# A change to a kernel

A Trainium2 kernel in Tile. Each change is traced through the code before it is run; then its result is given, and at the end why.

## The inputs

From the reference program:

~~~python
kernel_name = 'mk_adj_resnorm_d2_adj_512_b98d68'
def setup_inputs(seed: int = 0):
    np.random.seed(seed)
    _w = jnp.asarray
    def _rec_inputs():
        import jax
        import jax.numpy as jnp
        _gk = jax.random.key(seed)
        x = -0.0002928 + 1 * jax.random.normal(jax.random.fold_in(_gk, 1), (32, 512, 512), jnp.float32)
        _a = jax.random.bernoulli(jax.random.fold_in(_gk, 2), 0.0625, (512, 512))
        _a = jnp.logical_or(_a, jnp.swapaxes(_a, -1, -2))
        _a = jnp.logical_or(_a, jnp.eye(512, dtype=bool))
        _af = _a.astype(jnp.float32)
        adj = _af
        return x, adj
    x, adj = _rec_inputs()
    def _L0_gnn_setup():
        import jax, jax.numpy as jnp
        import numpy as np
        B, N, D = (4, 2048, 512)
        H, HD = (8, 64)
        key = jax.random.key(seed)
        ks = jax.random.split(key, 6)
        x = jax.random.normal(ks[0], (B, N, D), dtype=jnp.float32)
        adj = (jax.random.uniform(ks[1], (N, N)) < 0.1).astype(jnp.float32)
        adj = jnp.maximum(adj, jnp.eye(N, dtype=jnp.float32))
        s = 0.02
        Wq = jax.random.normal(ks[2], (D, H * HD), dtype=jnp.float32) * s
        Wk = jax.random.normal(ks[3], (D, H * HD), dtype=jnp.float32) * s
        Wv = jax.random.normal(ks[4], (D, H * HD), dtype=jnp.float32) * s
        bq = jnp.zeros((H * HD,), dtype=jnp.float32)
        bk = jnp.zeros((H * HD,), dtype=jnp.float32)
        bv = jnp.zeros((H * HD,), dtype=jnp.float32)
        return {'x': x, 'adj': adj, 'Wq': Wq, 'bq': bq, 'Wk': Wk, 'bk': bk, 'Wv': Wv, 'bv': bv}
    _L0_gnn_all = _L0_gnn_setup()
    _L0_gnn_in = {k: v for k, v in _L0_gnn_all.items() if k in ('Wq', 'bq', 'Wk', 'bk', 'Wv', 'bv', )}
    del _L0_gnn_all
    def _L1_gnn_setup():
        import jax, jax.numpy as jnp
        import numpy as np
        B, N, D, O = (8, 4096, 512, 512)
        key = jax.random.key(seed)
        k1, k2, k3, k4 = jax.random.split(key, 4)
        x = jax.random.normal(k1, (B, N, D), dtype=jnp.float32)
        adj = jax.random.uniform(k2, (N, N), dtype=jnp.float32)
        weight = jax.random.normal(k3, (D, O), dtype=jnp.float32) * 0.02
        bias = jax.random.normal(k4, (O,), dtype=jnp.float32) * 0.02
        return {'x': x, 'adj': adj, 'weight': weight, 'bias': bias}
    _L1_gnn_all = _L1_gnn_setup()
    _L1_gnn_in = {k: v for k, v in _L1_gnn_all.items() if k in ('weight', 'bias', )}
    del _L1_gnn_all
    return {
        "x": x,
        "adj": adj,
        "L0_gnn_Wq": _L0_gnn_in["Wq"],
        "L0_gnn_bq": _L0_gnn_in["bq"],
        "L0_gnn_Wk": _L0_gnn_in["Wk"],
        "L0_gnn_bk": _L0_gnn_in["bk"],
        "L0_gnn_Wv": _L0_gnn_in["Wv"],
        "L0_gnn_bv": _L0_gnn_in["bv"],
        "L1_gnn_weight": _L1_gnn_in["weight"],
        "L1_gnn_bias": _L1_gnn_in["bias"],
    }
~~~

## The kernel

This version passes the check below.

~~~python
from contextlib import ExitStack
import concourse.bass as bass
import concourse.tile as tile
from concourse import mybir
from concourse.masks import make_identity
from concourse._compat import with_exitstack
FP = mybir.dt.float32
FR = mybir.dt.float32r
I32 = mybir.dt.int32
U8 = mybir.dt.uint8
AF = mybir.ActivationFunctionType
ALU = mybir.AluOpType
AX = mybir.AxisListType
EPS = 1e-5
NEG = -1.0e9
P = 128
HD = 64
EPSILON = 2.0 ** -12
SHRINK = 1.0 - 2.0 ** -13
SQ = 32
TURNS = 6
GROUP = 4
BOUND = 1.0e20
def load_row(nc, pool, v, name):
    t = pool.tile([P, v.shape[0]], FP, name=name)
    nc.sync.dma_start(t, bass.AP(tensor=v.tensor, offset=v.offset, ap=[[0, P], [1, v.shape[0]]]))
    return t
def load_col(nc, pool, v, name):
    t = pool.tile([P, v.shape[0] // P], FP, name=name)
    nc.sync.dma_start(t, v.rearrange("(c p) -> p c", p=P))
    return t
def load_weight(pool, w, name, queue):
    t = pool.tile([P, w.shape[0] // P, w.shape[1]], FP, name=name)
    queue.dma_start(t, w.rearrange("(c p) f -> p c f", p=P))
    return t
@with_exitstack
def general_kernel(ctx: ExitStack, tc, x, adj, Wq, bq, Wk, bk, Wv, bv, W1, b1, out):
    nc = tc.nc
    B, N, D = x.shape
    H = Wq.shape[1] // HD
    NB, DB = N // P, D // P
    root = float(HD) ** 0.5
    consts = ctx.enter_context(tc.tile_pool(name="g_consts", bufs=1))
    work = ctx.enter_context(tc.tile_pool(name="g_work", bufs=1))
    psum = ctx.enter_context(tc.tile_pool(name="g_psum", bufs=1, space=bass.MemoryType.PSUM))
    ident = consts.tile([P, P], FP, name="g_ident")
    make_identity(nc, ident)
    eps = consts.tile([P, 1], FP, name="g_eps")
    nc.gpsimd.memset(eps, EPS)
    wq = load_weight(consts, Wq, "g_wq", nc.scalar)
    wk = load_weight(consts, Wk, "g_wk", nc.sync)
    wv = load_weight(consts, Wv, "g_wv", nc.scalar)
    w1 = load_weight(consts, W1, "g_w1", nc.scalar)
    bq_c = load_col(nc, consts, bq, "g_bq")
    bk_c = load_col(nc, consts, bk, "g_bk")
    bv_r = load_row(nc, consts, bv, "g_bv")
    b1_r = load_row(nc, consts, b1, "g_b1")
    adj_s = consts.tile([P, NB, N], FP, name="g_adj")
    nc.sync.dma_start(adj_s, adj.rearrange("(c p) m -> p c m", p=P))
    mask = consts.tile([P, NB, N], FP, name="g_mask")
    nc.vector.tensor_scalar(mask, adj_s, 0.0, NEG * root, op0=ALU.is_equal, op1=ALU.mult)
    def transpose(dst, src):
        for c in range(NB):
            pt = psum.tile([P, NB, P], FP, name="g_pt")
            for m in range(NB):
                nc.tensor.transpose(pt[:, m, :], src[:, c, m * P:(m + 1) * P], ident)
            nc.vector.tensor_copy(dst[:, :, c * P:(c + 1) * P], pt)
    def product(dst, left, right, bias=None, col=None):
        for r in range(NB):
            pm = psum.tile([P, N], FP, name="g_pm")
            for d in range(DB):
                nc.tensor.matmul(pm, left[:, d, r * P:(r + 1) * P], right[:, d, :],
                                 start=(d == 0), stop=(d == DB - 1))
            if bias is not None:
                nc.vector.tensor_add(dst[:, r, :], pm, bias)
            elif col is not None:
                nc.vector.tensor_scalar(dst[:, r, :], pm, col[:, r:r + 1], None, op0=ALU.add)
            else:
                nc.vector.tensor_copy(dst[:, r, :], pm)
    def norm(rows):
        stat = work.tile([P, NB, 2], FP, name="g_stat")
        for c in range(NB):
            st = work.tile([P, nc.vector.BN_STATS_DIM], FP, name="g_bnst")
            nc.vector.bn_stats(st, rows[:, c, :])
            nc.vector.bn_aggr(stat[:, c, :], st)
        rstd = work.tile([P, NB], FP, name="g_rstd")
        nc.scalar.activation(rstd, stat[:, :, 1], AF.Sqrt, bias=eps)
        nc.vector.reciprocal(rstd, rstd)
        for c in range(NB):
            nc.vector.tensor_scalar(rows[:, c, :], rows[:, c, :], stat[:, c, 0:1], rstd[:, c:c + 1],
                                    op0=ALU.subtract, op1=ALU.mult)
    adjT = consts.tile([P, NB, N], FP, name="g_adjT")
    transpose(adjT, adj_s)
    with tc.For_i(0, B, 1) as b:
        rows = work.tile([P, NB, D], FP, name="g_x")
        nc.sync.dma_start(rows, x[bass.ds(b, 1)].rearrange("o (c p) d -> p (o c) d", p=P))
        flip = work.tile([P, NB, N], FP, name="g_flip")
        transpose(flip, rows)
        q = work.tile([P, NB, N], FP, name="g_q")
        k = work.tile([P, NB, N], FP, name="g_k")
        v = work.tile([P, NB, D], FP, name="g_v")
        product(q, wq, flip, col=bq_c)
        product(k, wk, flip, col=bk_c)
        product(v, flip, wv, bias=bv_r)
        for c in range(NB):
            for h in range(H):
                lanes, hp = slice((h % 2) * HD, (h % 2 + 1) * HD), h // 2
                ps = psum.tile([P, N], FP, name="g_ps")
                nc.tensor.matmul(ps, q[lanes, hp, c * P:(c + 1) * P], k[lanes, hp, :], start=True, stop=True)
                neg = work.tile([P, N], FP, name="g_neg")
                nmax = work.tile([P, 1], FP, name="g_nmax")
                total = work.tile([P, 1], FP, name="g_sum")
                nc.vector.tensor_tensor_reduce(neg, ps, mask[:, c, :], scale=-1.0 / root, scalar=3.0e38,
                                               op0=ALU.add, op1=ALU.min, accum_out=nmax)
                e = work.tile([P, 1, N], FP, name="g_e")
                nc.scalar.activation(e[:, 0, :], neg, AF.Exp, bias=nmax, scale=-1.0, accum_out=total)
                pt = psum.tile([P, NB, P], FP, name="g_pt")
                for j in range(NB):
                    nc.tensor.transpose(pt[:, j, :], e[:, 0, j * P:(j + 1) * P], ident)
                et = work.tile([P, NB, P], FP, name="g_et")
                nc.vector.tensor_copy(et, pt)
                po = psum.tile([P, HD], FP, name="g_po")
                for j in range(NB):
                    nc.tensor.matmul(po, et[:, j, :], v[:, j, h * HD:(h + 1) * HD],
                                     start=(j == 0), stop=(j == NB - 1))
                nc.vector.reciprocal(total, total)
                att = work.tile([P, HD], FP, name="g_att")
                nc.vector.tensor_scalar(att, po, total, None, op0=ALU.mult)
                row = rows[:, c, h * HD:(h + 1) * HD]
                nc.vector.tensor_add(row, row, att)
        norm(rows)
        y = work.tile([P, NB, N], FP, name="g_flip")
        product(y, rows, adjT)
        for c in range(NB):
            nc.vector.tensor_add(rows[:, c, :], rows[:, c, :], b1_r)
        z = work.tile([P, NB, D], FP, name="g_v")
        product(z, y, w1)
        nc.vector.tensor_add(rows, rows, z)
        norm(rows)
        nc.sync.dma_start(out[bass.ds(b, 1)].rearrange("o (c p) d -> p (o c) d", p=P), rows)
def gnn_resnorm_kernel(tc, *args):
    nc = tc.nc
    with tc.tile_pool(name="verdict", bufs=1) as keep:
        verdict = keep.tile([1, 1], I32, name="verdict")
        fast_kernel(tc, verdict, *args)
        amiss = nc.values_load(verdict[0:1, 0:1], min_val=0, max_val=1,
                               skip_runtime_bounds_check_because="it is a comparison's result, 0 or 1")
        with tc.If(amiss > 0):
            general_kernel(tc, *args)
HIGH, REST, BOTH = 0, 1, 2
@with_exitstack
def fast_kernel(ctx: ExitStack, tc, verdict, x, adj, Wq, bq, Wk, bk, Wv, bv, W1, b1, out):
    nc = tc.nc
    B, N, D = x.shape
    H = Wq.shape[1] // HD
    HP = H // 2
    NB = N // P
    DB = D // P
    assert N == 512 and D == 512 and H * HD == D and B > 3
    root = float(HD) ** 0.5
    consts = ctx.enter_context(tc.tile_pool(name="consts", bufs=1))
    work = ctx.enter_context(tc.tile_pool(name="work", bufs=2))
    psum = ctx.enter_context(tc.tile_pool(name="psum", bufs=1, space=bass.MemoryType.PSUM))
    passing = ctx.enter_context(tc.tile_pool(name="passing", bufs=2, space=bass.MemoryType.DRAM))
    ctx.enter_context(tc.manual_schedule())
    def bank(*shape):
        return psum.tile([P, *shape], FP, name="bank", tag="bank", bufs=8)
    def plain(t):
        return t.bitcast(FP)
    X, IN = {}, {}
    def rows_tile(b):
        if b == B - 1:
            return work.tile([P, NB, D], FP, name="xlast", tag="wv", bufs=1)
        return work.tile([P, NB, D], FP, name="xs", bufs=2)
    def load(b):
        X[b] = rows_tile(b)
        nc.sync.dma_start(X[b], x[b].rearrange("(c p) d -> p c d", p=P))
    def load_block(b, c):
        IN[b, c] = work.tile([P, D], FP, name="xin", tag="turn", bufs=TURNS)
        (nc.scalar if c % 2 else nc.sync).dma_start(IN[b, c], x[b, c * P:(c + 1) * P, :])
    def load_squares(b, d):
        if b < B:
            IN[b, d] = work.tile([P, N // SQ, SQ], FP, name="xin", tag="turn", bufs=TURNS)
            place_squares(IN[b, d], x[b], d)
    def place_squares(t, rows, d):
        for i in range(P // SQ):
            cols = rows[:, d * P + i * SQ:d * P + (i + 1) * SQ]
            nc.sync.dma_start(t[i * SQ:(i + 1) * SQ, :, :], cols.rearrange("(j r) f -> r j f", r=SQ))
    RAW = {}
    def load_raw(which, w, m):
        if m % 2 == 0:
            RAW[which, m // 2] = work.tile([P, 2, DB, P], FP, name="e", bufs=8)
        nc.sync.dma_start(RAW[which, m // 2][:, m % 2, :, :],
                          w[:, m * P:(m + 1) * P].rearrange("(c p) f -> p c f", p=P))
    def load_halves(which, w, name, bufs):
        for i in range(2):
            RAW[which, i] = work.tile([P, 2, D], FP, name=name, bufs=bufs)
            nc.sync.dma_start(RAW[which, i], w[2 * i * P:2 * (i + 1) * P, :].rearrange("(c p) f -> p c f", p=P))
    load_block(0, 0)
    load_raw("q", Wq, 0)
    for c in range(1, NB):
        load_block(0, c)
    load_raw("k", Wk, 0)
    bq_c = load_col(nc, consts, bq, "bq_c")
    bk_c = load_col(nc, consts, bk, "bk_c")
    for m in range(1, DB):
        load_raw("q", Wq, m)
        load_raw("k", Wk, m)
    adj_s = work.tile([P, NB, N // SQ, SQ], FP, name="xs", bufs=2)
    for c in range(NB):
        place_squares(adj_s[:, c, :, :], adj, c)
    load_halves("v", Wv, "e", 8)
    bv_r = load_row(nc, consts, bv, "bv_r")
    ident = consts.tile([P, P], FP, name="ident")
    make_identity(nc, ident)
    ones = consts.tile([P, 1], FP, name="ones")
    nc.gpsimd.memset(ones, 1.0)
    eps = consts.tile([P, 1], FP, name="eps")
    nc.gpsimd.memset(eps, EPS)
    zero = consts.tile([P, 1], FP, name="zero")
    nc.gpsimd.memset(zero, 0.0)
    watched = consts.tile([P, 2, NB, GROUP], FP, name="watched")
    nc.gpsimd.memset(watched, 0.0)
    adjT = work.tile([P, NB, N], FR, name="adjT", bufs=1)
    inexact = consts.tile([P, NB], FP, name="inexact")
    gap = consts.tile([P, NB, N], U8, name="gap")
    def adjacency(c):
        turned = work.tile([P, N], FP, name="attT")
        nc.vector.transpose(turned, adj_s[:, c, :, :].rearrange("p j f -> p (j f)"))
        nc.scalar.activation(adjT[:, c, :], turned, AF.Copy)
        nc.vector.tensor_scalar(gap[:, c, :], turned, 0.0, None, op0=ALU.is_equal)
    def look_for_low_half(c):
        kept = work.tile([P, N], FR, name="kept", tag="turn", bufs=TURNS)
        squares = adj_s[:, c, :, :].rearrange("p j f -> p (j f)")
        nc.scalar.activation(kept, squares, AF.Copy)
        cut = work.tile([P, N], FP, name="attT")
        nc.vector.tensor_tensor(cut, squares, plain(kept), op=ALU.not_equal)
        nc.vector.tensor_reduce(inexact[:, c:c + 1], cut, axis=AX.X, op=ALU.add)
    XT, QT, KT, V = {}, {}, {}, {}
    PAIRS = GROUP // 2
    def split_high(high, a):
        nc.scalar.activation(high, a, AF.Copy, scale=EPSILON * SHRINK)
    def split_rest(rest, high, a):
        nc.vector.scalar_tensor_tensor(rest, plain(high), -1.0 / EPSILON, a, op0=ALU.mult, op1=ALU.add)
    def split_both(both, high, rest, engine=nc.gpsimd):
        engine.tensor_sub(both, plain(high), plain(rest))
    def split_weight(high, rest, w):
        nc.scalar.activation(high, w, AF.Copy, scale=SHRINK / EPSILON)
        nc.vector.scalar_tensor_tensor(rest, w, 1.0 / EPSILON, plain(high), op0=ALU.mult, op1=ALU.subtract)
    def both_of_weight(both, high, rest):
        nc.vector.scalar_tensor_tensor(both, plain(high), -EPSILON, plain(rest), op0=ALU.mult, op1=ALU.add)
    def both_of_weight_beside(both, rest, w):
        temp = work.tile([P, N], FR, name="temp", tag="turn", bufs=TURNS)
        nc.scalar.activation(temp, w, AF.Copy, scale=SHRINK)
        nc.gpsimd.tensor_sub(both, plain(rest), plain(temp))
    def factors():
        return [work.tile([P, DB, N], FR, name=f"factors{f}", bufs=1) for f in (HIGH, REST, BOTH)]
    def x_transpose(c):
        if c == 0:
            XT[0] = factors()
        pt = bank(DB, P)
        for d in range(DB):
            nc.tensor.transpose(pt[:, d, :], IN[0, c][:, d * P:(d + 1) * P], ident)
        high, rest = (XT[0][f][:, :, c * P:(c + 1) * P] for f in (HIGH, REST))
        split_high(high, pt)
        split_rest(rest, high, pt)
    def x_both(c, engine):
        split_both(*(XT[0][f][:, :, c * P:(c + 1) * P] for f in (BOTH, HIGH, REST)), engine)
    TURN = {}
    def turn_squares(b, d):
        TURN[b, d] = work.tile([P, N], FP, name="turn", bufs=TURNS)
        nc.vector.transpose(TURN[b, d], IN.pop((b, d)).rearrange("p j f -> p (j f)"))
    def split_x(b, d):
        if d == 0:
            XT[b] = factors()
        high, rest, both = (XT[b][f][:, d, :] for f in range(3))
        a = TURN.pop((b, d))
        split_high(high, a)
        split_rest(rest, high, a)
        split_both(both, high, rest)
    def turns(b):
        return [(turn_squares, b, d) for d in range(DB)] if b < B else []
    def splits_of_x(b):
        return [(split_x, b, d) for d in range(DB)] if b < B else []
    SEQUENCE = [(which, m) for m in range(DB) for which in "qk"]
    CHUNK, KEPT = {}, {}
    AHEAD = 3
    MADE = {}
    def chunk():
        return work.tile([P, 3, DB, P], FR, name="stream", bufs=AHEAD)
    def make_chunk(n):
        which, m = SEQUENCE[n]
        if n < DB:
            made = early[:, n, :, :, :]
        elif n < DB + AHEAD:
            made = chunk()
        else:
            made = work.tile([P, 3, DB, P], FR, name="last_chunk", tag="xs", bufs=2)
        MADE[n] = CHUNK[0, which, m] = made
        split_weight(made[:, HIGH, :, :], made[:, REST, :, :], RAW[which, m // 2][:, m % 2, :, :])
    def finish_chunk(n):
        made = MADE[n]
        both_of_weight(made[:, BOTH, :, :], made[:, HIGH, :, :], made[:, REST, :, :])
    def keep_chunk(n):
        which, m = SEQUENCE[n]
        KEPT[which, m] = passing.tile([P, 3, DB, P], FP, name=f"kept_{which}{m}", bufs=1)
        nc.sync.dma_start(KEPT[which, m], plain(MADE.pop(n)))
    def fetch_chunk(n):
        b, (which, m) = n // len(SEQUENCE), SEQUENCE[n % len(SEQUENCE)]
        if b >= B:
            return
        CHUNK[b, which, m] = chunk()
        nc.sync.dma_start(plain(CHUNK[b, which, m]), KEPT[which, m])
    def one_pass(f, pm, left, right):
        for d in range(DB):
            nc.tensor.matmul(pm, left(f, d), right(f, d), start=(f != REST and d == 0),
                             stop=(f != HIGH and d == DB - 1))
    def three_passes(near, far, left, right):
        for f, pm in ((HIGH, near), (REST, near), (BOTH, far)):
            one_pass(f, pm, left, right)
    def finish_projection(b, which, m, near, far):
        bias, store = {"q": (bq_c, QT), "k": (bk_c, KT)}[which]
        t = store[b, m] = work.tile([P, N], FP, name=which, tag=f"{which}{m // PAIRS}", bufs=PAIRS)
        nc.scalar.activation(t, near, AF.Identity, bias=bias[:, m:m + 1], scale=1.0 + EPSILON)
        nc.vector.tensor_add(t, far, t)
    def project(b, which, m):
        n = b * len(SEQUENCE) + SEQUENCE.index((which, m))
        near, far = bank(N), bank(N)
        w, xt = CHUNK.pop((b, which, m)), XT[b]
        three_passes(near, far, lambda f, d: w[:, f, d, :], lambda f, d: xt[f][:, d, :])
        if b > 0:
            fetch_chunk(n + AHEAD)
        finish_projection(b, which, m, near, far)
    def project_first_two():
        ends = []
        xt = XT[0]
        for which, m in SEQUENCE[:2]:
            ends.append((CHUNK[0, which, m], bank(N), bank(N)))
        for fs in ((HIGH, REST), (BOTH,)):
            for w, near, far in ends:
                for f in fs:
                    one_pass(f, far if f == BOTH else near, lambda f, d: w[:, f, d, :], lambda f, d: xt[f][:, d, :])
        return [(finish_projection, 0, which, m, near, far) for (which, m), (w, near, far) in zip(SEQUENCE, ends)]
    def project_values(b, r):
        near, far = bank(N), bank(N)
        xt = XT[b]
        three_passes(near, far, lambda f, d: xt[f][:, d, r * P:(r + 1) * P], lambda f, d: wv[:, f, d, :])
        t = V[b, r] = work.tile([P, N], FP, name="v", bufs=NB)
        nc.vector.scalar_tensor_tensor(t, near, 1.0 + EPSILON, bv_r, op0=ALU.mult, op1=ALU.add)
        nc.vector.tensor_add(t, far, t)
    def projections(b):
        return [(project, b, which, m) for which, m in SEQUENCE] if b < B else []
    def values(b):
        return [(project_values, b, r) for r in range(NB)] if b < B else []
    STAT, RSTD, SHIFT, HIGHS, LOWS = {}, {}, {}, {}, {}
    def statistics(b, which, c):
        if b + which not in STAT:
            STAT[b + which] = work.tile([P, 2 * NB, 2], FP, name="stat", bufs=3)
            RSTD[b + which] = work.tile([P, 2 * NB], FP, name="rstd", bufs=3)
            SHIFT[b + which] = work.tile([P, 2 * NB], FP, name="shift", bufs=3)
        st = work.tile([P, nc.vector.BN_STATS_DIM], FP, name="bnst")
        nc.vector.bn_stats(st, X[b][:, c, :])
        nc.vector.bn_aggr(STAT[b + which][:, which * NB + c, :], st)
    def square_root(t, slots):
        nc.scalar.activation(RSTD[t][:, slots], STAT[t][:, slots, 1], AF.Sqrt, bias=eps)
    def invert_root(t, slots):
        rstd = RSTD[t][:, slots]
        nc.vector.reciprocal(rstd, rstd)
        nc.vector.scalar_tensor_tensor(SHIFT[t][:, slots], STAT[t][:, slots, 0], -1.0, rstd,
                                       op0=ALU.mult, op1=ALU.mult)
    def normalise(t, slot):
        row = X[t - slot // NB][:, slot % NB, :]
        nc.scalar.activation(row, row, AF.Identity, bias=SHIFT[t][:, slot:slot + 1],
                             scale=RSTD[t][:, slot:slot + 1])
    def split(b, d):
        cols = X[b][:, :, d * P:(d + 1) * P]
        room = d // PAIRS if b == B - 2 else 0
        high = work.tile([P, NB, P], FR, name="high", tag=f"q{room}", bufs=PAIRS)
        low = work.tile([P, NB, P], FR, name="low", tag=f"k{room}", bufs=PAIRS)
        HIGHS[b, d], LOWS[b, d] = high, low
        nc.scalar.activation(high, cols, AF.Copy)
        if b == B - 2:
            nc.vector.tensor_sub(low, cols, plain(high))
        else:
            nc.gpsimd.tensor_sub(low, cols, plain(high))
    def store(b, blocks=None):
        for c in blocks or ():
            nc.sync.dma_start(out[b, c * P:(c + 1) * P, :], X[b][:, c, :])
        if blocks is None:
            nc.sync.dma_start(out[b].rearrange("(c p) d -> p c d", p=P), X[b])
    YT = {}
    def split_y(b, d, pm, engine=nc.gpsimd):
        high, rest, both = (YT[b][f][:, d, :] for f in range(3))
        split_high(high, pm)
        split_rest(rest, high, pm)
        split_both(both, high, rest, engine)
    def aggregate(b, d):
        if d == 0:
            YT[b] = factors()
        pm = bank(N)
        parts = [part[:, m, :] for part in (HIGHS.pop((b, d)), LOWS.pop((b, d))) for m in range(NB)]
        for n, part in enumerate(parts):
            nc.tensor.matmul(pm, part, adjT[:, n % NB, :], start=(n == 0), stop=(n == 2 * NB - 1))
        if b < B - 2 and d + PAIRS < DB:
            split(b, d + PAIRS)
        split_y(b, d, pm)
    def split_rows(b, c):
        halves = work.tile([P, 2, D], FR, name="halves", tag="e", bufs=8)
        high, low = halves[:, 0, :], halves[:, 1, :]
        HIGHS[b, c], LOWS[b, c] = high, low
        row = X[b][:, c, :]
        nc.scalar.activation(high, row, AF.Copy)
        nc.vector.tensor_sub(low, row, plain(high))
    def add_bias(b, c):
        nc.gpsimd.tensor_add(X[b][:, c, :], X[b][:, c, :], b1_r)
    def aggregate_rows(b):
        banks = [bank(N) for _ in range(DB)]
        for c in range(NB):
            for d, pm in enumerate(banks):
                for part in (LOWS[b, c], HIGHS[b, c]):
                    nc.tensor.matmul(pm, part[:, d * P:(d + 1) * P], adjT[:, c, :],
                                     start=(c == 0 and part is LOWS[b, c]), stop=(c == NB - 1 and part is HIGHS[b, c]))
        YT[b] = factors()
        for d, pm in enumerate(banks):
            split_y(b, d, pm, nc.gpsimd if d < 2 else nc.vector)
    def convolve(b, r):
        near, far = bank(N), bank(N)
        yt = YT[b]
        three_passes(near, far, lambda f, d: yt[f][:, d, r * P:(r + 1) * P], lambda f, d: w1[:, f, d, :])
        row = X[b][:, r, :]
        nc.vector.scalar_tensor_tensor(row, near, 1.0 + EPSILON, row, op0=ALU.mult, op1=ALU.add)
        nc.vector.tensor_add(row, far, row)
    def aggregation(b):
        return [[(f, b, d) for d in range(DB)] if b >= 0 else [] for f in (split, aggregate)]
    def convolution(b):
        return [(convolve, b, r) for r in range(NB)] if b >= 0 else []
    E, ES, OUT, AT, ROWS, PART, INVERSE, TURNED, PASSED = ({} for _ in range(9))
    def scores(b, g):
        later = []
        for hp in range(g * PAIRS, (g + 1) * PAIRS):
            for j in range(NB):
                e = E[b, hp, j] = work.tile([P, 2, N], FP, name="e", bufs=8)
                ps = [bank(N) for _ in range(2)]
                for s in range(2):
                    lanes = slice(s * HD, (s + 1) * HD)
                    keys, queries = KT[b, hp][lanes, :], QT[b, hp][lanes, :]
                    nc.tensor.matmul(ps[s], keys[:, j * P:(j + 1) * P], queries, start=True, stop=True)
                for s in range(2):
                    nc.vector.scalar_tensor_tensor(e[:, s, :], gap[:, j, :], NEG * root, ps[s],
                                                   op0=ALU.mult, op1=ALU.add)
                nc.scalar.activation(e, e, AF.Exp, scale=1.0 / root)
            added = [(add_exponentials, b, hp, j) for j in range(1, NB)]
            if hp % PAIRS:
                later = added
            else:
                run(added)
        return later
    def add_exponentials(b, hp, j):
        if j == 1:
            ES[b, hp] = work.tile([P, 2, N], FP, name="es", bufs=PAIRS)
        nc.gpsimd.tensor_add(ES[b, hp], ES[b, hp] if j > 1 else E[b, hp, 0], E[b, hp, j])
    def attend(b, hp):
        po = bank(N)
        for j in range(NB):
            e = E.pop((b, hp, j))
            for s in range(2):
                h = 2 * hp + s
                nc.tensor.matmul(po[s * HD:(s + 1) * HD, :], V[b, j][:, h * HD:(h + 1) * HD], e[:, s, :],
                                 start=(j == 0), stop=(j == NB - 1))
        OUT[b, hp] = po
    def turn_out(b, hp):
        po = OUT.pop((b, hp))
        at = AT[b, hp] = work.tile([P, N], FP, name="attT")
        if b == B - 1:
            nc.scalar.activation(at, po, AF.Copy)
            return
        nc.vector.transpose(at, po)
        TURNED[b, hp] = passing.tile([P, N], FP, name="turned")
        nc.sync.dma_start(TURNED[b, hp], at)
    def fetch_rows(b, hp):
        rows = ROWS[b, hp] = work.tile([P, NB, P], FP, name="rows")
        turned = TURNED.pop((b, hp)).rearrange("(i r) (c j f) -> j r c i f", r=SQ, c=NB, f=SQ)
        for j in range(P // SQ):
            nc.sync.dma_start(rows[j * SQ:(j + 1) * SQ, :, :].rearrange("p c (i f) -> p c i f", f=SQ), turned[j])
    def fold_squares(b, hp):
        if hp % PAIRS == 0:
            PART[b, hp // PAIRS] = work.tile([P, P // SQ, NB, GROUP], FP, name="part", bufs=1)
        part = PART[b, hp // PAIRS]
        es = ES.pop((b, hp))
        squares = [work.tile([P, N], FP, name="square", tag="turn", bufs=TURNS) for _ in range(2)]
        for s in range(2):
            nc.vector.transpose(squares[s], es[:, s, :])
        for s in range(2):
            nc.vector.tensor_reduce(part[:, :, :, 2 * (hp % PAIRS) + s].rearrange("p i c -> p c i"),
                                    squares[s].rearrange("p (c i f) -> p c i f", c=NB, f=SQ), axis=AX.X,
                                    op=ALU.add)
        if hp % PAIRS == PAIRS - 1:
            PASSED[b, hp // PAIRS] = passing.tile([P, P // SQ, NB * GROUP], FP, name="passed")
            nc.sync.dma_start(PASSED[b, hp // PAIRS], part.rearrange("p i c h -> p i (c h)"))
    def fetch_parts(b, g):
        part = PART[b, g].rearrange("p a c h -> p a (c h)")
        passed = PASSED.pop((b, g)).rearrange("(a r) i x -> i r a x", r=SQ)
        for i in range(P // SQ):
            nc.sync.dma_start(part[i * SQ:(i + 1) * SQ, :, :], passed[i])
    def add_up(b, g):
        both = work.tile([P, 2, NB, GROUP], FP, name="inverse")
        total, inverse = both[:, 0, :, :], both[:, 1, :, :]
        nc.vector.tensor_reduce(total, PART.pop((b, g)).rearrange("p a c h -> p c h a"), axis=AX.X, op=ALU.add)
        nc.vector.reciprocal(inverse, total)
        nc.gpsimd.tensor_add(watched, watched, both)
        INVERSE[b, g] = inverse
    def inverse_of(b, hp):
        first = 2 * hp % GROUP
        return INVERSE[b, 2 * hp // GROUP][:, :, first:first + 2]
    def scale_rows(b, hp):
        rows, inverse = ROWS[b, hp], inverse_of(b, hp)
        for c in range(NB):
            for s in range(2):
                part = rows[:, c, s * HD:(s + 1) * HD]
                nc.scalar.activation(part, part, AF.Identity, bias=zero, scale=inverse[:, c, s:s + 1])
    def add_rows(b, hp):
        cols = X[b][:, :, hp * P:(hp + 1) * P]
        nc.gpsimd.tensor_add(cols, cols, ROWS.pop((b, hp)))
    def turn_back(b, hp):
        pt = OUT[b, hp] = bank(NB, 2, HD)
        for c in range(NB):
            nc.tensor.transpose(pt[:, c, :, :], AT[b, hp][:, c * P:(c + 1) * P], ident)
    def last_residual(b, hp):
        pt = OUT.pop((b, hp))
        nc.vector.tensor_mul(pt, pt, inverse_of(b, hp)[:, :, :, None].to_broadcast([P, NB, 2, HD]))
        cols = X[b][:, :, hp * P:(hp + 1) * P]
        nc.vector.tensor_add(cols, pt.rearrange("p c s d -> p c (s d)"), cols)
    def judge():
        seen = consts.tile([P, 3], FP, name="seen")
        nc.vector.tensor_reduce(seen[:, 0:2], watched.rearrange("p k c h -> p k (c h)"), axis=AX.X, op=ALU.add)
        nc.vector.tensor_reduce(seen[:, 2:3], inexact, axis=AX.X, op=ALU.add)
        well = consts.tile([P, 4], FP, name="well")
        nc.vector.tensor_scalar(well[:, 0:2], seen[:, 0:2], BOUND, None, op0=ALU.is_le)
        nc.vector.tensor_scalar(well[:, 2:3], seen[:, 2:3], 0.0, None, op0=ALU.is_equal)
        nc.vector.tensor_reduce(well[:, 3:4], well[:, 0:3], axis=AX.X, op=ALU.min)
        return well[:, 3:4]
    def run(units):
        for unit in units:
            unit[0](*unit[1:])
    still = work.tile([P, N], FP, name="attT")[:, 0:P]
    nc.vector.memset(still, 0.0)
    pm = bank(P)
    def stay_warm(times):
        for _ in range(times):
            nc.tensor.matmul(pm, still, still, start=True, stop=True)
    early = work.tile([P, DB, 3, DB, P], FR, name="early", tag="w1", bufs=1)
    stay_warm(7)
    x_transpose(0)
    x_both(0, nc.gpsimd)
    make_chunk(0)
    stay_warm(2)
    for c in range(1, NB):
        x_transpose(c)
        x_both(c, nc.gpsimd if c < NB - 1 else nc.vector)
        stay_warm(1)
    stay_warm(2)
    make_chunk(1)
    finish_chunk(0)
    finish_chunk(1)
    def load_last_weight():
        RAW["w1"] = work.tile([P, DB, D], FP, name="xs", bufs=2)
        nc.sync.dma_start(RAW["w1"], W1.rearrange("(c p) f -> p c f", p=P))
    def split_values_weight(d):
        w = RAW["v", d // 2][:, d % 2, :]
        split_weight(wv[:, HIGH, d, :], wv[:, REST, d, :], w)
        both_of_weight_beside(wv[:, BOTH, d, :], wv[:, REST, d, :], w)
    def split_last_weight(d):
        split_weight(w1[:, HIGH, d, :], w1[:, REST, d, :], RAW["w1"][:, d, :])
        both_of_weight(w1[:, BOTH, d, :], w1[:, HIGH, d, :], w1[:, REST, d, :])
    def norm(t, which):
        if t - which < 0:
            return []
        lo, hi = which * NB, (which + 1) * NB
        return [(square_root, t, slice(lo, hi)), (invert_root, t, slice(lo, hi))] + [
            (normalise, t, slot) for slot in range(lo, hi)]
    def folds(b, g):
        return [(fold_squares, b, hp) for hp in range(g * PAIRS, (g + 1) * PAIRS)]
    def survey(b, which=1):
        return [(statistics, b, which, c) for c in range(NB)] if b >= 0 else []
    def residuals(b, g):
        return [[(f, b, hp) for hp in range(g * PAIRS, (g + 1) * PAIRS)] for f in (scale_rows, add_rows)]
    def biases(b):
        return [(add_bias, b, c) for c in range(NB)] if b >= 0 else []
    def merge(units, behind):
        merged = []
        for k in range(max(len(units), len(behind))):
            merged += units[k:k + 1] + (behind[k] if k < len(behind) else [])
        return merged
    def take_scores(b, g):
        run(scores(b, g))
    def iteration(b):
        units = projections(b + 1)
        scaled, added = residuals(b, 0)
        later_scaled, later_added = residuals(b, 1)
        turned, divided = turns(b + 2), splits_of_x(b + 2)
        splits, gathered = aggregation(b - 1)
        squares = [(load_squares, b + 2, d) for d in range(DB)]
        folded = folds(b, 1)
        attend(b, 0)
        turn_out(b, 0)
        run(survey(b - 2)[NB - 1:])
        attend(b, 1)
        turn_out(b, 1)
        if b > 0:
            fetch_parts(b, 0)
        take_scores(b, 1)
        fetch_rows(b, 0)
        fetch_rows(b, 1)
        if b == 0:
            seen = [(look_for_low_half, c) for c in range(NB)]
            run(merge(units[:4], [[(fold_squares, b, 1), (fetch_parts, b, 0)], seen[:2], seen[2:],
                                  [(add_up, b, 0)] + folded[:1]]))
        else:
            old, young = norm(b - 1, 1), norm(b - 1, 0)
            spare = [(split_last_weight, d) for d in range(DB)] if b == 1 else []
            roots = slice(0, 2 * NB if b > 1 else NB)
            if b == 1:
                run(survey(0, 0))
            run(merge(units[:4], [[(add_up, b, 0)], folded[:1] + [(square_root, b - 1, roots)],
                                  [(invert_root, b - 1, roots)] + old[2:] + spare[:2],
                                  ([(store, b - 2)] if b > 1 else []) + young[2:] + spare[2:]]))
        attend(b, 2)
        run(folded[1:])
        turn_out(b, 2)
        if b == 0:
            load_last_weight()
        load(b)
        attend(b, 3)
        turn_out(b, 3)
        fetch_parts(b, 1)
        run(scaled)
        later = scores(b + 1, 0)
        run(added + later)
        run(merge(units[4:], [[(fetch_rows, b, 2), (fetch_rows, b, 3)], [(add_up, b, 1)], [(fold_squares, b + 1, 0)], []]))
        units = values(b + 1)
        run(merge(units, [splits[:1], splits[1:2] + [(fold_squares, b + 1, 1)] + squares, later_scaled,
                          later_added]))
        if b == B - 2:
            load(B - 1)
        run(merge(gathered, [turned[:1], turned[1:2], turned[2:3], turned[3:] + biases(b - 1)]))
        fresh, seen = survey(b, 0), survey(b - 1)
        if b == B - 2:
            seen = []
        if b > 0:
            run(merge(convolution(b - 1)[:NB if b < B - 2 else NB // 2],
                      [fresh[:2], fresh[2:], seen[:2], seen[2:3]]))
        run(divided)
    def last_halves(b):
        splits, gathered = aggregation(b - 1)
        attend(b, 0)
        turn_out(b, 0)
        attend(b, 1)
        turn_out(b, 1)
        take_scores(b, 1)
        turn_back(b, 0)
        turn_back(b, 1)
        fetch_parts(b, 0)
        run(norm(b - 1, 0) + convolution(b - 2)[NB // 2:] + splits)
        attend(b, 2)
        turn_out(b, 2)
        attend(b, 3)
        turn_out(b, 3)
        turn_back(b, 2)
        turn_back(b, 3)
        run([(add_up, b, 0)] + folds(b, 1) + [(fetch_parts, b, 1), (last_residual, b, 0), (last_residual, b, 1)])
        run(merge(gathered, [[unit] for unit in survey(b - 2)]) + norm(b - 1, 1))
        store(b - 2)
        run([(add_up, b, 1), (last_residual, b, 2), (last_residual, b, 3)])
    units = projections(0)
    ends = project_first_two()
    for n in range(2, 4):
        make_chunk(n)
        finish_chunk(n)
    run(ends)
    adjacency(0)
    wv = work.tile([P, 3, DB, N], FR, name="wv", bufs=1)
    for n in range(2, len(units)):
        if n + 2 < len(units):
            make_chunk(n + 2)
            finish_chunk(n + 2)
        run(units[n:n + 1])
        if n < 5:
            adjacency(n - 1)
        if n > 3:
            split_values_weight(n - 4)
    for n in range(AHEAD):
        keep_chunk(n)
    for d in range(2):
        load_squares(1, d)
    for n in range(AHEAD, len(units)):
        keep_chunk(n)
    for d in range(2, DB):
        load_squares(1, d)
    for n in range(AHEAD):
        fetch_chunk(len(SEQUENCE) + n)
    w1 = work.tile([P, 3, DB, N], FR, name="w1", bufs=1)
    b1_r = load_row(nc, consts, b1, "b1_r")
    take_scores(0, 0)
    run(merge(values(0), [[unit] for unit in turns(1)]))
    run(splits_of_x(1))
    fold_squares(0, 0)
    for b in range(B - 1):
        iteration(b)
    last_halves(B - 1)
    t = B - 1
    rest, final = convolution(t - 1), convolution(t)
    ahead, seen, next_ = norm(t, 0), survey(t - 1), norm(t, 1)
    run(biases(t - 1) + survey(t, 0) + ahead[:2])
    for c in range(NB):
        run(ahead[2 + c:3 + c])
        split_rows(t, c)
        run(rest[c:c + 1] + seen[c:c + 1])
    for c in range(NB):
        add_bias(t, c)
    run(next_[:2])
    aggregate_rows(t)
    run(next_[2:])
    store(t - 1)
    well = judge()
    for table, name, shape in ((STAT, "stat", (2 * NB, 2)), (RSTD, "rstd", (2 * NB,)), (SHIFT, "shift", (2 * NB,))):
        table[t + 1] = work.tile([P, *shape], FP, name=name, bufs=3)
    for r, unit in enumerate(final):
        run([unit])
        statistics(t, 1, r)
        slot = slice(NB + r, NB + r + 1)
        square_root(t + 1, slot)
        invert_root(t + 1, slot)
        if r == NB - 1:
            row = X[t][:, r, :]
            nc.vector.tensor_scalar(row, row, STAT[t + 1][:, NB + r, 0:1], RSTD[t + 1][:, NB + r:NB + r + 1],
                                    op0=ALU.subtract, op1=ALU.mult)
        else:
            normalise(t + 1, NB + r)
        store(t, [r])
        if r == 1:
            pm = bank(N)
            nc.tensor.matmul(pm[0:1, 0:1], well, ones[:, 0:1], start=True, stop=True)
            nc.vector.tensor_scalar(verdict, pm[0:1, 0:1], P - 0.5, None, op0=ALU.is_lt)
_INS = ["x", "adj", "L0_gnn_Wq", "L0_gnn_bq", "L0_gnn_Wk", "L0_gnn_bk", "L0_gnn_Wv", "L0_gnn_bv",
        "L1_gnn_weight", "L1_gnn_bias"]
def kernel(**inputs):
    import numpy as np
    import concourse.bacc as bacc
    from concourse.bass_utils import run_bass_kernel_spmd
    nc = bacc.Bacc("TRN2", target_bir_lowering=False, num_devices=1)
    arrays, args = {}, []
    for name in _INS:
        a = np.ascontiguousarray(inputs[name])
        arrays[f"in_{name}_dram"] = a
        args.append(nc.dram_tensor(f"in_{name}_dram", a.shape, mybir.dt.from_np(a.dtype), kind="ExternalInput").ap())
    shape = arrays["in_x_dram"].shape
    args.append(nc.dram_tensor("out_dram", shape, FP, kind="ExternalOutput").ap())
    with tile.TileContext(nc) as tc:
        gnn_resnorm_kernel(tc, *args)
    r = run_bass_kernel_spmd(nc, [arrays], core_ids=[0])
    return r.results[0]["out_dram"]
~~~

## The check

Each version is built for the chip and then run in the instruction-level simulator with its race detector on. The run must end, and the outputs must be finite and agree with the reference within bounds. A version can fail by a data race, a semaphore race, a deadlock, NaN or inf, wrong values, a read of memory that it has not written, or a refusal by the build. The simulator fills memory that was never written with NaN and refuses most reads of bytes that still belong to an earlier tile. Tile gives a tile its slot at its first write; tiles of one tag take their slots in the order in which the code first writes them, while other ready work may be reordered; a deadlock over slots is found when the kernel is built.

## Change 1, to the kernel above

~~~diff
--- before.py
+++ after.py
@@ -206,6 +206,7 @@
     for m in range(1, DB):
         load_raw("q", Wq, m)
         load_raw("k", Wk, m)
+    last_chunk = work.tile([P, 3, DB, P], FR, name="last_chunk", tag="xs", bufs=2)
     adj_s = work.tile([P, NB, N // SQ, SQ], FP, name="xs", bufs=2)
     for c in range(NB):
         place_squares(adj_s[:, c, :, :], adj, c)
@@ -295,7 +296,7 @@
         elif n < DB + AHEAD:
             made = chunk()
         else:
-            made = work.tile([P, 3, DB, P], FR, name="last_chunk", tag="xs", bufs=2)
+            made = last_chunk
         MADE[n] = CHUNK[0, which, m] = made
         split_weight(made[:, HIGH, :, :], made[:, REST, :, :], RAW[which, m // 2][:, m % 2, :, :])
     def finish_chunk(n):
@@ -379,10 +380,7 @@
         low = work.tile([P, NB, P], FR, name="low", tag=f"k{room}", bufs=PAIRS)
         HIGHS[b, d], LOWS[b, d] = high, low
         nc.scalar.activation(high, cols, AF.Copy)
-        if b == B - 2:
-            nc.vector.tensor_sub(low, cols, plain(high))
-        else:
-            nc.gpsimd.tensor_sub(low, cols, plain(high))
+        (nc.vector if b == B - 2 or d >= PAIRS else nc.gpsimd).tensor_sub(low, cols, plain(high))
     def store(b, blocks=None):
         for c in blocks or ():
             nc.sync.dma_start(out[b, c * P:(c + 1) * P, :], X[b][:, c, :])
@@ -423,13 +421,23 @@
         YT[b] = factors()
         for d, pm in enumerate(banks):
             split_y(b, d, pm, nc.gpsimd if d < 2 else nc.vector)
+    def finish_row(b, r, near, far):
+        row = X[b][:, r, :]
+        nc.vector.scalar_tensor_tensor(row, near, 1.0 + EPSILON, row, op0=ALU.mult, op1=ALU.add)
+        nc.vector.tensor_add(row, far, row)
     def convolve(b, r):
         near, far = bank(N), bank(N)
         yt = YT[b]
         three_passes(near, far, lambda f, d: yt[f][:, d, r * P:(r + 1) * P], lambda f, d: w1[:, f, d, :])
-        row = X[b][:, r, :]
-        nc.vector.scalar_tensor_tensor(row, near, 1.0 + EPSILON, row, op0=ALU.mult, op1=ALU.add)
-        nc.vector.tensor_add(row, far, row)
+        finish_row(b, r, near, far)
+    def convolve_two(b):
+        ends = [(r, bank(N), bank(N)) for r in range(2)]
+        yt = YT[b]
+        for f in (HIGH, REST, BOTH):
+            for r, near, far in ends:
+                one_pass(f, far if f == BOTH else near, lambda f, d: yt[f][:, d, r * P:(r + 1) * P],
+                         lambda f, d: w1[:, f, d, :])
+        return [(finish_row, b, r, near, far) for r, near, far in ends]
     def aggregation(b):
         return [[(f, b, d) for d in range(DB)] if b >= 0 else [] for f in (split, aggregate)]
     def convolution(b):
@@ -484,7 +492,7 @@
             nc.sync.dma_start(rows[j * SQ:(j + 1) * SQ, :, :].rearrange("p c (i f) -> p c i f", f=SQ), turned[j])
     def fold_squares(b, hp):
         if hp % PAIRS == 0:
-            PART[b, hp // PAIRS] = work.tile([P, P // SQ, NB, GROUP], FP, name="part", bufs=1)
+            PART[b, hp // PAIRS] = work.tile([P, P // SQ, NB, GROUP], FP, name="part", bufs=2)
         part = PART[b, hp // PAIRS]
         es = ES.pop((b, hp))
         squares = [work.tile([P, N], FP, name="square", tag="turn", bufs=TURNS) for _ in range(2)]
@@ -563,15 +571,17 @@
     finish_chunk(0)
     finish_chunk(1)
     def load_last_weight():
-        RAW["w1"] = work.tile([P, DB, D], FP, name="xs", bufs=2)
-        nc.sync.dma_start(RAW["w1"], W1.rearrange("(c p) f -> p c f", p=P))
+        for d in range(DB):
+            RAW["w1", d] = work.tile([P, D], FP, name="raw", tag="qk"[d % 2] + "0", bufs=PAIRS)
+            nc.sync.dma_start(RAW["w1", d], W1[d * P:(d + 1) * P, :])
     def split_values_weight(d):
         w = RAW["v", d // 2][:, d % 2, :]
         split_weight(wv[:, HIGH, d, :], wv[:, REST, d, :], w)
         both_of_weight_beside(wv[:, BOTH, d, :], wv[:, REST, d, :], w)
     def split_last_weight(d):
-        split_weight(w1[:, HIGH, d, :], w1[:, REST, d, :], RAW["w1"][:, d, :])
-        both_of_weight(w1[:, BOTH, d, :], w1[:, HIGH, d, :], w1[:, REST, d, :])
+        w = RAW.pop(("w1", d))
+        split_weight(w1[:, HIGH, d, :], w1[:, REST, d, :], w)
+        both_of_weight_beside(w1[:, BOTH, d, :], w1[:, REST, d, :], w)
     def norm(t, which):
         if t - which < 0:
             return []
@@ -603,7 +613,7 @@
         folded = folds(b, 1)
         attend(b, 0)
         turn_out(b, 0)
-        run(survey(b - 2)[NB - 1:])
+        run(survey(b - 2)[NB // 2:])
         attend(b, 1)
         turn_out(b, 1)
         if b > 0:
@@ -611,64 +621,67 @@
         take_scores(b, 1)
         fetch_rows(b, 0)
         fetch_rows(b, 1)
+        look = []
+        if b < 2:
+            look = [(look_for_low_half, c) for c in range(b * PAIRS, (b + 1) * PAIRS)]
         if b == 0:
-            seen = [(look_for_low_half, c) for c in range(NB)]
-            run(merge(units[:4], [[(fold_squares, b, 1), (fetch_parts, b, 0)], seen[:2], seen[2:],
-                                  [(add_up, b, 0)] + folded[:1]]))
+            run(merge(units[:4], [[(fold_squares, b, 1), (fetch_parts, b, 0)], [], [(add_up, b, 0)], folded[:1]]))
         else:
             old, young = norm(b - 1, 1), norm(b - 1, 0)
-            spare = [(split_last_weight, d) for d in range(DB)] if b == 1 else []
             roots = slice(0, 2 * NB if b > 1 else NB)
             if b == 1:
                 run(survey(0, 0))
             run(merge(units[:4], [[(add_up, b, 0)], folded[:1] + [(square_root, b - 1, roots)],
-                                  [(invert_root, b - 1, roots)] + old[2:] + spare[:2],
-                                  ([(store, b - 2)] if b > 1 else []) + young[2:] + spare[2:]]))
+                                  [(invert_root, b - 1, roots)] + old[2:],
+                                  ([(store, b - 2)] if b > 1 else []) + young[2:]]))
         attend(b, 2)
-        run(folded[1:])
         turn_out(b, 2)
-        if b == 0:
-            load_last_weight()
+        run(look)
         load(b)
         attend(b, 3)
         turn_out(b, 3)
-        fetch_parts(b, 1)
         run(scaled)
         later = scores(b + 1, 0)
         run(added + later)
-        run(merge(units[4:], [[(fetch_rows, b, 2), (fetch_rows, b, 3)], [(add_up, b, 1)], [(fold_squares, b + 1, 0)], []]))
+        run(merge(units[4:], [folded[1:] + [(fetch_rows, b, 2), (fetch_rows, b, 3), (fetch_parts, b, 1)], [(load_last_weight,)] if b == 0 else [],
+                              [(fold_squares, b + 1, 0)], []]))
         units = values(b + 1)
-        run(merge(units, [splits[:1], splits[1:2] + [(fold_squares, b + 1, 1)] + squares, later_scaled,
-                          later_added]))
+        run(merge(units, [splits[:1], splits[1:2] + [(add_up, b, 1), (fold_squares, b + 1, 1)] + squares,
+                          later_scaled, later_added]))
         if b == B - 2:
             load(B - 1)
-        run(merge(gathered, [turned[:1], turned[1:2], turned[2:3], turned[3:] + biases(b - 1)]))
+        shift = biases(b - 1)
+        run(merge(gathered, [turned[:1], turned[1:2] + shift[:1], turned[2:3] + shift[1:2], turned[3:] + shift[2:]]))
         fresh, seen = survey(b, 0), survey(b - 1)
         if b == B - 2:
-            seen = []
-        if b > 0:
-            run(merge(convolution(b - 1)[:NB if b < B - 2 else NB // 2],
-                      [fresh[:2], fresh[2:], seen[:2], seen[2:3]]))
+            run(merge(convolution(b - 1)[:NB // 2], [fresh[:2], fresh[2:]]))
+        elif b > 0:
+            run(merge(convolution(b - 1), [[], fresh[:2], fresh[2:], seen[:2]]))
         run(divided)
+        if b == 0:
+            run([(split_last_weight, d) for d in range(DB)])
     def last_halves(b):
         splits, gathered = aggregation(b - 1)
+        young = norm(b - 1, 0)
         attend(b, 0)
         turn_out(b, 0)
         attend(b, 1)
         turn_out(b, 1)
+        fetch_parts(b, 0)
+        add_up(b, 0)
         take_scores(b, 1)
         turn_back(b, 0)
         turn_back(b, 1)
-        fetch_parts(b, 0)
-        run(norm(b - 1, 0) + convolution(b - 2)[NB // 2:] + splits)
+        run(young[:1] + [(last_residual, b, 0), (last_residual, b, 1)] + young[1:2] + folds(b, 1)[:1])
+        run(convolution(b - 2)[NB // 2:] + young[2:] + splits)
         attend(b, 2)
         turn_out(b, 2)
         attend(b, 3)
         turn_out(b, 3)
         turn_back(b, 2)
         turn_back(b, 3)
-        run([(add_up, b, 0)] + folds(b, 1) + [(fetch_parts, b, 1), (last_residual, b, 0), (last_residual, b, 1)])
-        run(merge(gathered, [[unit] for unit in survey(b - 2)]) + norm(b - 1, 1))
+        run(folds(b, 1)[1:] + [(fetch_parts, b, 1)])
+        run(merge(gathered, [[unit, shift] for unit, shift in zip(survey(b - 2), biases(b - 1))]) + norm(b - 1, 1))
         store(b - 2)
         run([(add_up, b, 1), (last_residual, b, 2), (last_residual, b, 3)])
     units = projections(0)
@@ -710,21 +723,20 @@
     t = B - 1
     rest, final = convolution(t - 1), convolution(t)
     ahead, seen, next_ = norm(t, 0), survey(t - 1), norm(t, 1)
-    run(biases(t - 1) + survey(t, 0) + ahead[:2])
+    run(survey(t, 0) + ahead[:2])
     for c in range(NB):
-        run(ahead[2 + c:3 + c])
+        run(ahead[2 + c:3 + c] + rest[c:c + 1])
         split_rows(t, c)
-        run(rest[c:c + 1] + seen[c:c + 1])
     for c in range(NB):
         add_bias(t, c)
-    run(next_[:2])
+    run(seen + next_[:2])
     aggregate_rows(t)
     run(next_[2:])
     store(t - 1)
     well = judge()
     for table, name, shape in ((STAT, "stat", (2 * NB, 2)), (RSTD, "rstd", (2 * NB,)), (SHIFT, "shift", (2 * NB,))):
         table[t + 1] = work.tile([P, *shape], FP, name=name, bufs=3)
-    for r, unit in enumerate(final):
+    for r, unit in enumerate(convolve_two(t) + final[2:]):
         run([unit])
         statistics(t, 1, r)
         slot = slice(NB + r, NB + r + 1)
~~~

### Trace

1. Hunks in order.
- a. The `last_chunk` tile() call (tag `xs`, bufs 2) moves above `adj_s`; `make_chunk` uses it for n = 7.
- b. `split`: the engine for `low` is VectorE also when d >= 2.
- c. `finish_row` is factored out; `convolve_two` opens four banks at once.
- d. `part` goes from bufs 1 to 2.
- e. `load_last_weight`: four [128,512] tiles in tags q0, k0, q0, k0 instead of one `xs` tile; `split_last_weight` uses `both_of_weight_beside` (tag `turn`).
- f. `iteration`: `survey(b-2)` from block 2; `look` moves; `folded[1:]`, `fetch_parts(b,1)`, `add_up(b,1)` move later; biases interleave; the w1 split moves to the end of b = 0.
- g. `last_halves`: `fetch_parts`, `add_up`, residuals and biases are reordered.
- h. Tail: `split_rows`, `seen` and `convolve_two` are reordered.

2. Tag `xs`, first-write order: `adj_s`, `last_chunk`, X[0], X[1], X[2]. The hoisted call alters nothing by itself, since the slot comes at the first write. `last_chunk` is released after `project(0,"k",3)` and `keep_chunk(7)`, both in the prologue. X[0] takes that slot at `load(0)`.
`adj_s` is now read until `look` for c = 2, 3 in iteration 1. `run(look)` stands directly before `load(b)`, so X[1] gets the `adj_s` slot once those reads finish. `look` needs a `turn` slot (`kept`) and an `attT` slot (`cut`). `attT` holders are `at` tiles, freed by the DMA in `turn_out`, with no dependence on X[1]. `load(2)` needs X[0] freed by `(store, 0)`, which is in the fourth merge entry of iteration 2, earlier. No cycle.

3. Tag `turn` (6 slots) at `look`. IN[b+2] is loaded in the values merge and consumed by `turned` and `divided` in the same iteration. So at `look` nothing long-lived is held. In the values merge `(fold_squares, b+1, 1)` precedes `squares`, as before. At the end of iteration 0 the `temp` tiles follow `run(divided)`, whose readers precede them.

4. Tags q0 and k0 (2 slots each). In iteration 0, `units[:4]` write QT[1,0], QT[1,1], KT[1,0], KT[1,1], which are read by `scores(1,0)`. `load_last_weight` follows in the `units[4:]` merge and takes those four slots after the score matmuls. `splits` is empty for b = 0 (`aggregation(-1)`). The raw tiles are released by `split_last_weight` at the end of iteration 0, before `units[:4]` of iteration 1 asks for q0 and k0. Each tile is 2 KiB per partition, the same as QT.

5. `w1` shares its single slot with `early`. `early` is last read by the projections for n < 4 and `keep_chunk`, in the prologue. The first matmul reader of `w1` is `convolution(0)` in iteration 1, after the split. The value of `both`: the old form was rest − EPSILON·high, with high ≈ w·SHRINK/EPSILON. The new form is rest − round(w·SHRINK). EPSILON is a power of two, so both agree. GpSimd operands are all in SBUF.

6. `part`. With `fetch_parts(b,1)` and `add_up(b,1)` later, PART[b,1] is live when `(fold_squares, b+1, 0)` writes PART[b+1,0]. Two slots are needed and given. PART[b+1,1] is first written by `folded[:1]` in iteration b+1, after `add_up(b,1)`. Growth is 256 bytes per partition. `fetch_parts(b,1)` follows `folded[1:]`, which sets PASSED. `add_up(b,1)` is in values entry 1, before `later_scaled` in entry 2.

7. Tag `es` (2 slots): is moving `folded[1:]` a cycle? Before `scores(b+1,0)`, ES[b,2] is freed by `folded[:1]`, and ES[b,3] is still held. `scores` adds ES[b+1,0] into the free slot. Then `run(added + later)` writes ES[b+1,1] on GpSimd, which needs ES[b,3] freed. That happens in `fold_squares(b,3)`, now written later, after `project(b+1,"q",2)`.
What does that fold depend on? On VectorE it follows `tensor_add(t, far, t)` of that projection. That needs PE matmuls into free banks, a prefetched chunk, XT[b+1], and a q1 slot freed by `take_scores(b,1)`. Score banks are freed by VectorE's writes into `e`, which precede. The `e` slots were freed by `attend(b,2)` and `attend(b,3)`. The fold needs ES[b,3], whose adds were issued on GpSimd in `take_scores(b,1)`, before the blocked add, and two free `turn` slots. Nothing in this chain runs on GpSimd after the blocked add. The chain is acyclic: GpSimd stalls until VectorE's fold ends. Whether `tc.manual_schedule()` accepts a release written after the waiting write is not printed.

8. `inverse` (2 slots). INVERSE[b,0] is read by `scaled` before `add_up(b,1)`; INVERSE[b,1] is read by `later_scaled` before the next `add_up`. `add_up(b,1)` adds to `watched` on GpSimd after the stalled add, which by then has cleared. `rows` slots: `added` precedes `later` on GpSimd, so `fetch_rows(b,2)` gets its slot.

9. Statistics coverage. Iteration b surveys blocks 0, 1 of b−1 (`seen[:2]`); iteration b+1 surveys blocks 2, 3 before the square root. For b = 29, batch 28 gets 0, 1, and iteration 30 completes it. Batch 29 is surveyed whole in `last_halves`, after `convolution(29)[2:]`. `fresh` for b ≥ 1 covers all four blocks after `later_added`. Key b+which and bufs 3 are unchanged.

10. Biases. `shift[0]` follows `aggregate(b-1,1)`. For b−1 < 30, `aggregate` d = 0 and 1 emit splits 2 and 3, so all splits read X before any bias write, and Tile orders the write after those reads. All four shifts precede the convolution. In `last_halves(31)`, `splits` holds all four for batch 30, run before `gathered`; the removed `biases(t-1)` is replaced exactly once.

11. `last_halves` banks (8). OUT 0 and 1 are freed by the ScalarE copies. The score banks drain. The two `turn_back` banks are now released earlier, by `last_residual`. `fetch_parts(31,0)` follows `fold_squares(31,1)` of iteration 30. `last_residual(31,0)` writes X[31], loaded in iteration 30. The q1 and k1 slots for splits 2, 3 are freed by `take_scores(31,1)`. The `turn_back` 2, 3 banks are held over `gathered`, one bank each: within 8. `young[0]`, then `young[1]`, then the normalises keep their order.

12. Tail. `normalise(31,c)` precedes `split_rows(31,c)`. `seen` follows all four `rest` convolutions and precedes `next_[:2]`. `add_bias(31,c)` follows the splits. `convolve_two` uses four distinct banks; each `near` has start on HIGH d = 0 and stop on REST d = 3, each `far` its own group. The lambdas are consumed within the loop, so r binds correctly. The list order gives r = 0, 1, 2, 3. `inexact` gets columns 0–1 at b = 0 and 2–3 at b = 1, before `judge`.

13. No unwritten read, wrong order or true cycle was found. The riskiest new access is the write of ES[b+1,1] in `run(added + later)`, closed by `folded[1:]` in the next merge, which does not depend on GpSimd's later work. A slot deadlock at build is the remaining risk. The forecast is a pass.

Verdict before the run: it passes the check (chance of passing: 62 in 100).

### Result

The version passed the check.

## Why change 1 passed

A near version deadlocked:

~~~text
DeadlockException: Deadlock detected!
Tile part_1020 (needed by I-1025, InstTensorReduce from kernel.py::501) is waiting for a slot of tag 'part' (without tag= or offset=, a tile's tag is its name) of pool 'work' (bufs=1); all of that tag's slots are held by part_805.
Tile bank_1146 (needed by I-1155, InstMatmult from kernel.py::316) is waiting for a slot of tag 'bank' (without tag= or offset=, a tile's tag is its name) of pool 'psum' (bufs=8); all of that tag's slots are held by bank_1028, bank_1046, bank_1047, bank_1063, bank_1064, bank_1112, bank_1113, bank_1145.
If the tiles on a line above must be live at the same time, raise bufs= for their tag or give some of them another tag.
[cut]
~~~

From that version to this one (the hunks that bear on the fault; 8 others are left out):

~~~diff
--- before.py
+++ after.py
@@ -492,5 +493,5 @@
     def fold_squares(b, hp):
         if hp % PAIRS == 0:
-            PART[b, hp // PAIRS] = work.tile([P, P // SQ, NB, GROUP], FP, name="part", bufs=1)
+            PART[b, hp // PAIRS] = work.tile([P, P // SQ, NB, GROUP], FP, name="part", bufs=2)
         part = PART[b, hp // PAIRS]
         es = ES.pop((b, hp))
~~~

The weakest place is tag `part`. The change moves `(add_up, b, 1)`, whose reduce is the last reader of PART[b,1], into the `values(b + 1)` merge, behind `(fold_squares, b + 1, 0)` in the `units[4:]` merge. That fold allocates PART[b+1,0], so two `part` tiles are live at once. Both the fold's `tensor_reduce` and the reduce in `add_up` run on VectorE, whose instructions `tc.manual_schedule()` keeps in the order written.

The near version kept `bufs=1`. Its message shows `part_1020`, needed by an InstTensorReduce, waiting on `part_805`; these are likely PART[1,0] and PART[0,1]. The `bank` line is likely a consequence: VectorE stalls, eight banks stay held, and a matmul waits for a ninth. The rule comes from the message: tiles of one tag that are live together need that many `bufs`.

The line `name="part", bufs=2` closes it. Two slots suffice: PART[b+1,1] is first written by `folded[:1]` of the next iteration, after `add_up(b,1)`. In the original kernel `bufs=1` was safe because `[(add_up, b, 1)]` stood one merge entry before `[(fold_squares, b + 1, 0)]`.

The other eight hunks that differ are not printed, and no run of them alone is shown. The build found that deadlock, so no program existed; the simulator pass settles nothing about the chip.

The trace in hindsight. Step 6 decided it: PART[b,1] is live when `(fold_squares, b+1, 0)` writes PART[b+1,0], and two slots are given; its 256 bytes recount (4·4·4·4). Step 3 holds in "at `look` nothing long-lived is held": the IN and TURN tiles written before `look` have already been consumed by their transposes and by `split_x`, and the `square` tiles of a fold are read within that fold. Step 7 rested on unprinted behaviour of `tc.manual_schedule()`; the pass settles that the late release of the `es` slot builds and runs. Step 13 ranked `es` as riskiest, while the near version's run points to `part`.

To carry over. When a reordering moves the last reader of a pooled tile behind the first write of the next tile of the same tag on the same engine, count the tiles then live and compare the count with that tag's `bufs`.
